# A change to a kernel

A Trainium2 kernel in raw Bass. Each change is traced through the code before it is run; then its result is given, and at the end why.

## The inputs

From the reference program:

~~~python
kernel_name = 'mk_conv_attn_hybrid_d2_conv_nhwc768_r4_7e7bc7'
~~~

The reference program's inputs, by name, type and shape:

~~~text
x: float32 [8, 32, 32, 192]
L0_conv_qkv_w: float32 [192, 576]
L0_conv_qkv_b: float32 [576]
L0_conv_proj_w: float32 [192, 192]
L0_conv_proj_b: float32 [192]
L0_conv_rel_pos_h: float32 [63, 16]
L0_conv_rel_pos_w: float32 [63, 16]
L1_attn_Wq: float32 [192, 192]
L1_attn_bq: float32 [192]
L1_attn_Wk: float32 [192, 192]
L1_attn_bk: float32 [192]
L1_attn_Wv: float32 [192, 192]
L1_attn_bv: float32 [192]
L1_ffn_W1: float32 [16, 192, 192]
L1_ffn_b1: float32 [16, 192]
L1_ffn_W2: float32 [16, 192, 192]
L1_ffn_b2: float32 [16, 192]
L1_ffn_Wg: float32 [16, 192]
L1_ffn_bg: float32 [16]
~~~

## The kernel

This version passes the check below. Parts that the changes do not touch are left out, as marked.

~~~python
from contextlib import ExitStack
import concourse.bass as bass
import numpy as np
from concourse import mybir
F32 = mybir.dt.float32
F16 = mybir.dt.float16
I32 = mybir.dt.int32
ALU = mybir.AluOpType
ACT = mybir.ActivationFunctionType
AX = mybir.AxisListType
P = 128
B, HI, WI, C = 8, 32, 32, 192
L = HI * WI
T = B * L
NH, HD = 12, 16
GH = 4
NG = NH // GH
STEPS = B * NG
CC = C // 2
KT = L // P
QH = L // 512
VW = 2 * HD
REL = HI + WI
PAIR = 2 * L
ROUNDS = T // PAIR
NCH = 3
GROUPS = 32
MAXSCALE = 64.0
E_N = 16
def make_identity(nc, pool, ident, done):
    nc.gpsimd.memset(ident[:, :], 0.0).then_inc(done, 1)
    pool.wait_ge(done, 1)
    nc.gpsimd.affine_select(out=ident[:, :], in_=ident[:, :], compare_op=ALU.not_equal, fill=1.0,
# ... lines 34 to 44 stand in the diff
    PER_BLK = HALVES // BLK
    MAXBLK = BLK - 3
    EARLY = PER_BLK * (BLK - MAXBLK)
    ITERS = STEPS // 2
    with ExitStack() as ctx:
        def sb(n, shape, dt):
            return ctx.enter_context(nc.sbuf_tensor(f"{name}_{n}", shape, dt))
        def sem(n):
            return ctx.enter_context(nc.semaphore(f"{name}_{n}"))
        if rel:
            A = [[sb(f"qrows{i}_{c}", [KR, GH, L], F16) for c in range(NA)] for i in range(2)]
            K = [sb(f"krows{i}", [KR, GH, L], F16) for i in range(2)]
            AM = [head.AM, [sb(f"qmax1_{h}", [P, 2, L], F16) for h in range(2)]]
        else:
            A = [[sb(f"qrows{i}", [KR, GH, L], F16)] for i in range(2)]
            K = [sb(f"krows{i}", [KR, GH, L], F16) for i in range(2)]
            AM = [head.AM, [sb("qmax1", [P, 2, L], F16)] * 2]
        KM = [head.KM, sb("kmax1", [P, 2, L], F16)]
        V = [sb(f"v{i}", [P, KT, GH, VW], F32) for i in range(2)]
        PT = sb("probs", [P, 2, GH, 512], F32)
# ... lines 65 to 70 stand in the diff
        psR = ctx.enter_context(nc.psum_tensor(f"{name}_psR", [P, 3, 512], F32))
        psO = ctx.enter_context(nc.psum_tensor(f"{name}_psO", [P, 512], F32))
        const_done = sem("const_done")
        const_dma = sem("const_dma")
        const_km = [head.const_km, sem("const_km1")]
        loaded = [sem(f"loaded{i}") for i in range(2)]
        loadedm = [head.loadedm, sem("loadedm1")]
        relrow = [sem(f"relrow{c}") for c in range(2)]
        mrow = sem("mrow")
        scores = sem("scores")
        exped = sem("exped")
# ... lines 82 to 87 stand in the diff
        paced = sem("paced")
        stored = [sem(f"stored{i}") for i in range(QH)]
# ... lines 90 to 146 stand in the diff
        def qk_pair(s, part, kind, r):
            return QK[s, part, kind].rearrange("(r p d) t -> r d p t", p=2, r=2)[r]
        def rel_w(s, half):
            return RL[s, half].rearrange("(k h) t -> k h t", h=GH)
# ... lines 151 to 157 stand in the diff
            def load_rel(s, buf, c, half):
                w, h = QR + WI * half, RH + 4 * half
                pool.dma_start(A[buf][c][w:w + WI, :, :], rel_w(s, half)).then_inc(loaded[buf], 16)
                if half == 0:
                    pool.dma_start(A[buf][c][RH:RH + 8, :, :], RLH[s, c].rearrange("i (k h) t -> (i k) h t", h=GH))\
                        .then_inc(loaded[buf], 16)
            def load_values(s, buf, part):
                x = slice(KT // 2 * part, KT // 2 * part + KT // 2)
                pool.dma_start(V[buf][:, x, :, :], VN[s][:, x, :, :]).then_inc(loaded[buf], 16)
            def load_max_terms(s, buf, r, n):
                of = slice(64 * r + HD * n, 64 * r + HD * n + HD)
                pool.dma_start(AM[buf][0][of, :, :], qk_pair(s, TERMS[n][0], 0, r)).then_inc(loadedm[buf], 16)
                pool.dma_start(KM[buf][of, :, :], qk_pair(s, TERMS[n][1], 1, r)).then_inc(loadedm[buf], 16)
            def load_max_rel(s, buf, r, half):
                am, at = AM[buf][half], 64 * r
                if half == 1:
                    pool.dma_start(am[at:at + HD, :, :], qk_pair(s, 0, 0, r)).then_inc(loadedm[buf], 16)
                pool.dma_start(am[at + HD:at + HD + WI, :, :],
                               RL[s, 0].rearrange("(k r p) t -> r k p t", p=2, r=2)[r]).then_inc(loadedm[buf], 16)
# ... lines 177 to 236 stand in the diff
                nc.sync.sem_inc(stored[qh], 16)
            def every(rows, n):
                k, t = rows.shape
                return rows.rearrange("k (o t) -> k o t", o=1).to_broadcast([k, n, t])
            for r in range(2 if rel else 0):
                at = 64 * r + HD
                sp.dma_start(KM[1][at:at + WI, :, :], every(onehot_dram[HI:REL, :], 2)).then_inc(const_km[1], 16)
                for half in range(2):
                    cols = slice(512 * half, 512 * half + 512)
                    sp.dma_start(KM[1][at + WI:64 * r + 64, :, cols],
                                 every(onehot_dram[16 * half:16 * half + 16, cols], 2)).then_inc(const_km[1], 16)
            for i in range(2):
                if rel:
                    kh = bass.AP(onehot_dram.tensor, onehot_dram.offset, [[L, 4], [4 * L + P, KT], [1, P]])
                    for half in range(2):
                        w, h = QR + WI * half, RH + 4 * half
                        sp.dma_start(K[i][w:w + WI, :, :], every(onehot_dram[HI:REL, :], GH)).then_inc(const_dma, 16)
# ... lines 254 to 262 stand in the diff
                if early is not None and u == 0 and not first:
                    early.tokens(sp, (i - 1) * early.per, ROUNDS * PAIR // P - (ITERS - 2) * early.per if last else early.per)
                for blk in range(BLK):
                    if rel and blk % KT < KT - 2:
                        rel_rows(s, u, blk + 2)
                    if early is not None and first and blk % 5 == 3:
                        sp.wait_ge(pvdone, s * PVS + blk + 2)
                        early.weights(sp, u, blk // 5)
                    if early is not None and last and u == 0 and blk == 6:
                        for qh in range(QH):
                            sp.wait_ge(stored[qh], 16 + 16 * 2 * NG)
# ... lines 274 to 287 stand in the diff
                for u in range(2):
                    step(i, u, JOBS, base_of(i), False, False)
            for u in range(2):
                step(ITERS - 1, u, JOBS_LAST, base_of(ITERS - 1), False, True)
            for qh in range(QH):
# ... lines 293 to 306 stand in the diff
                else:
                    pe.wait_ge(otc, halves + QH * j[1] + j[2] + 2)
                    for qt in range(4):
                        mm = nc.tensor.transpose(psR[:, slot, P * qt:P * qt + P],
                                                 OT[:, j[2], P * qt:P * qt + P], ident[:, :])
# ... lines 312 to 323 stand in the diff
                if kt == 0:
                    pe.wait_ge(otc, halves + qh + 1)
                for h in range(GH):
# ... lines 327 to 463 stand in the diff
            for u in range(2):
                step(ITERS - 1, u, JOBS_LAST, base_of(ITERS - 1), slot_of)
def project(nc, name, first, IN, W, CONST, QK, VN, head, RL=None, RLH=None, ON=None, X2=None):
    NT = PAIR // P
    assert NCH == 3
    RX = 8
    EPS = 1e-5
    with ExitStack() as ctx:
        def sb(n, shape, dt=F32):
            return ctx.enter_context(nc.sbuf_tensor(f"{name}_{n}", shape, dt))
        def ps(n, shape):
            return ctx.enter_context(nc.psum_tensor(f"{name}_{n}", shape, F32))
        def sem(n):
            return ctx.enter_context(nc.semaphore(f"{name}_{n}"))
        def stored():
            return [sb(f"half{i}", [P, NCH, PAIR], F16) for i in range(2)], sb("v", [P, NT, NH, VW])
        if not first:
            HL, VT = stored()
            X = sb("x", [P, NT, C])
        XN = sb("xnT", [CC, 2, PAIR])
        QF = sb("qk", [P, NCH, PAIR])
        if first:
            X = sb("xT", [CC, 2, PAIR])
        else:
            O = sb("attn", [P, NT, C])
            XM = sb("xm", [P, NT, C])
        WQK = sb("wqk", [CC, 2, 2 * C])
        WV = sb("wv", [CC, 2, C])
        BV2 = sb("bv", [P, 2 * C])
        if first:
            RT = sb("relT", [P, 2, 2 * HI - 1, GH])
            RTS = [sb(f"relThalf{i}", [P, 2, 2 * HI - 1, GH], F16) for i in range(2)]
        if first:
            HL, VT = stored()
        BQK = sb("bqk", [P, NCH])
        SC = sb("sc", [P, NCH])
        psQ = ps("psQ", [P, 2, 512])
        psV = ps("psV", [P, 2, 512])
        psR = ps("psR", [P, 4, 512])
        PROJ = [psV[:, 0, :], psV[:, 1, :], psR[:, 0, :], psR[:, 1, :]]
        wload = sem("wload")
        tload = sem("tload")
        preset = sem("preset")
        xload = sem("xload")
# ... lines 508 to 517 left out
        if first:
# ... lines 519 to 525 left out
            HALF = sb("half", [CC, 4])
            RS = sb("rstd", [CC, 4])
            split = sem("split")
            RH = [[sb(f"rel{g}_{i}", [P, 2, PAIR], F16) for i in range(2)] for g in range(NG)]
# ... lines 530 to 542 left out
        else:
            OTs = sb("attnT", [CC, 2, 2, P])
            WP = sb("wproj", [CC, 2, C])
# ... lines 546 to 549 left out
            HALF = sb("half", [P, NT])
# ... lines 551 to 566 left out
        def rel_views(g, half, hw, x0, bank):
            src = psR[:, bank, :].rearrange("p (b x y) -> p b x y", b=2, x=RX)
            dst = RH[g][half][:, hw, :].rearrange("p (b h w) -> p b h w", b=2, h=HI)
# ... lines 570 to 573 left out
        def store_values(engine, j, done):
            engine.wait_ge(vt, j * (NT // 2) + NT // 2 + 2)
            engine.sem_inc(gate, 1)
            for b in range(2):
                for g in range(NG):
                    engine.dma_start(VN[j * (2 * NG) + (b * NG + g)],
                                     VT[:, b * KT:b * KT + KT, GH * g:GH * g + GH, :]).then_inc(done, 16)
        def store_rows(engine, j, groups):
            engine.wait_ge(rlo, j * NR + (NR // NG if groups[0] == 0 else NR) + 4)
            engine.sem_inc(gate, 1)
            for g in groups:
                for half in range(2):
                    for b in range(2):
                        engine.dma_start(RLH[j * (2 * NG) + (b * NG + g)].rearrange("x i c t -> i x c t")[half],
                                         RH[g][half][:, 0, b * L:b * L + L]).then_inc(rst, 16)
        def store_columns(engine, j, groups, done):
            engine.wait_ge(rlo, j * NR + (2 * NR // NG if groups[0] == 0 else NR) + 4)
            engine.sem_inc(gate, 1)
            for g in groups:
                for half in range(2):
                    for b in range(2):
                        engine.dma_start(RL[j * (2 * NG) + (b * NG + g), half],
                                         RH[g][half][:, 1, b * L:b * L + L]).then_inc(done, 16)
        block = ctx.enter_context(nc.Block())
        @block.sync
        def _(sp):
# ... lines 600 to 608 left out
            if first:
                sp.dma_start(G[:, :], CONST["group"]).then_inc(wload, 16)
                sp.wait_ge(preset, 3)
                for r in range(2):
                    for h in range(GH):
                        for hw in range(2):
                            row = 64 * r + HD * h
# ... lines 616 to 659 left out
        def _(pool):
# ... lines 661 to 699 left out
        def _(pe):
# ... lines 701 to 706 left out
            def turn_attn(i, j):
# ... lines 708 to 712 left out
                for c in range(2):
                    mm = nc.tensor.transpose(psQ[0:CC, i % 2, P * c:P * c + P], O[:, i, CC * c:CC * c + CC], ident[:, :])
                mm.then_inc(otp, 1)
            def proj(i, j):
                pe.wait_ge(ots, j * NT + i + 3)
                pe.wait_ge(x2, j * NT + i + 1)
                for c in range(2):
                    mm = nc.tensor.matmul(PROJ[i % 4][:, 0:C], OTs[:, i % 2, c, :], WP[:, c, :], start=(c == 0), stop=(c == 1))
                mm.then_inc(pps, 1)
            def turn_x(i, j):
# ... lines 723 to 725 left out
                for c in range(2):
                    mm = nc.tensor.transpose(psR[0:CC, 2 + i % 2, P * c:P * c + P], XM[:, i, CC * c:CC * c + CC],
                                             ident[:, :])
                mm.then_inc(xtp, 1)
            def round_of(j, last):
# ... lines 731 to 742 left out
                for m in range(NCH):
                    for q in range(PAIR // 512):
# ... lines 745 to 747 left out
                        for c in range(2):
                            mm = nc.tensor.matmul(psQ[:, n % 2, :], WQK[:, c, P * m:P * m + P],
# ... lines 750 to 755 left out
                for t in range(NT):
# ... lines 757 to 760 left out
                    for c in range(2):
                        mm = nc.tensor.matmul(psV[:, t // 2 % 2, C * (t % 2):C * (t % 2) + C],
# ... lines 763 to 767 left out
                if first:
                    for n in range(0, NR, 2):
# ... lines 770 to 778 left out
                        for x in range(RX):
                            for i, (part, of) in enumerate(((0, 0), (0, 1), (1, 0))):
                                for side in range(2):
# ... lines 782 to 792 left out
                                    mm = nc.tensor.matmul(o[:, :, x, :], table.rearrange("p k h -> p (k h)"),
# ... lines 794 to 854 left out
        def _(dve):
# ... lines 856 to 921 left out
            def low_half(j, m, tokens=slice(0, PAIR)):
                dve.wait_ge(hi, j * NCH + m + 1)
                dve.wait_ge(qkst, j * 192 + 16)
                half = nc.vector.scalar_tensor_tensor(HL[1][:, m, tokens], QF[:, m, tokens], SC[:, m:m + 1],
# ... lines 926 to 988 left out
        def sb(n, shape, dt=F32):
            return ctx.enter_context(nc.sbuf_tensor(f"{name}_{n}", shape, dt))
        def ps(n, shape):
            return ctx.enter_context(nc.psum_tensor(f"{name}_{n}", shape, F32))
        def sem(n):
            return ctx.enter_context(nc.semaphore(f"{name}_{n}"))
# ... lines 995 to 1000 left out
        HALF = sb("half", [P, NT, 1])
# ... lines 1002 to 1018 left out
        TRI = sb("before", [P, P])
        ONE = sb("ones", [P, P])
        ident = sb("ident", [P, P])
        FILL = sb("empty", [P, LIST // P], I32)
# ... lines 1023 to 1190 left out
            def normalise(r):
                X, at = XR[:, tiles(r), :], r * NM
                dve.wait_ge(oload[r % 2], r // 2 * 96 + 96)
                for b in range(2):
                    x = X[:, KT * b:KT * b + KT, 0:C].rearrange("p t (g c) -> p t g c", g=NG)
                    ins = nc.vector.tensor_tensor(x, x, Os[r % 2][:, b].rearrange("p g t c -> p t g c"), ALU.add)
                ins.then_inc(x3, 1)
                dve.wait_ge(x3, r + 1)
                for t in range(NT):
                    ins = nc.vector.bn_stats(ST[:, t, :], X[:, t, 0:C])
                ins.then_inc(nm, 1)
                dve.wait_ge(nm, at + 1)
                for t in range(NT):
                    ins = nc.vector.bn_aggr(MV[:, t, :], ST[:, t, :])
                ins.then_inc(nm, 1)
                dve.wait_ge(nm, at + 2)
                if r >= 1:
                    dve.wait_ge(rsq, r)
                nc.vector.tensor_copy(X[:, :, C:C + 1], MV[:, :, 0:1]).then_inc(nm, 1)
                nc.vector.tensor_scalar(VE[:, :, :], MV[:, :, 1:2], EPS, None, ALU.add).then_inc(nm, 1)
# ... lines 1211 to 1258 left out
            def step(at, ins):
                ins.then_inc(fin, 1)
                dve.wait_ge(fin, at)
# ... lines 1262 to 1289 left out
        def sb(n, shape, dt=F32):
            return ctx.enter_context(nc.sbuf_tensor(f"{name}_{n}", shape, dt))
        def ps(n, shape):
            return ctx.enter_context(nc.psum_tensor(f"{name}_{n}", shape, F32))
        def sem(n):
            return ctx.enter_context(nc.semaphore(f"{name}_{n}"))
# ... lines 1296 to 1312 left out
        free = sem("free")
# ... lines 1314 to 1442 left out
    def __init__(self, nc, ctx, name, rel, QK, RL, RLH, onehot):
        def sb(n, shape, dt):
            return ctx.enter_context(nc.sbuf_tensor(f"{name}_{n}", shape, dt))
        def sem(n):
            return ctx.enter_context(nc.semaphore(f"{name}_{n}"))
        self.rel, self.QK, self.RL, self.RLH, self.onehot = rel, QK, RL, RLH, onehot
        self.AM = [sb(f"qmax0_{h}", [P, 2, L], F16) for h in range(2)] if rel else [sb("qmax0", [P, 2, L], F16)] * 2
        self.KM = sb("kmax0", [P, 2, L], F16)
        self.MX = sb("halfmax0", [P, GH * KT, 2], F32)
        self.MC = sb("rowmax", [P, GH * KT], F32)
        self.MT = sb("rowmaxT", [GH * KT, P], F16)
        self.ident = sb("ident", [P, P], F32)
        self.loadedm = sem("loadedm0")
        self.const_km = sem("const_km0")
        self.qkst, self.vst, self.xst = sem("qkst"), sem("vst"), sem("xst")
        self.last = sem("last")
        self.XST = ROUNDS * 384 - 192 + 16 if rel else ROUNDS * 64 + 16
        self.LAST = 96 + (192 if rel else 0)
# ... lines 1461 to 1468 left out
        def every(rows, n):
            k, t = rows.shape
            return rows.rearrange("k (o t) -> k o t", o=1).to_broadcast([k, n, t])
        KM, onehot = self.KM, self.onehot
# ... lines 1473 to 1501 left out
    per = 6
    XDONE = 16 * (STEPS // 2 - 1)
    WDONE = 16 * 6
    def __init__(self, nc, ctx, X2, weights):
        self.X = ctx.enter_context(nc.sbuf_tensor("f_x", [P, T // P, CM], F32))
        self.W = [ctx.enter_context(nc.sbuf_tensor(f"f_w{i}", [CC + 1, 2, E_N, C], F32)) for i in (1, 2)]
        self.O = ctx.enter_context(nc.sbuf_tensor("f_attn", [P, 2, NG, KT, GH * HD], F32))
        self.xl = ctx.enter_context(nc.semaphore("f_xl"))
        self.ol = ctx.enter_context(nc.semaphore("f_ol"))
        self.wl = ctx.enter_context(nc.semaphore("f_wl"))
        self.X2, self.given = X2, weights
# ... lines 1513 to 1565 left out
    rows = np.arange(NCH)[None, :] * P + np.arange(P)[:, None]
# ... lines 1567 to 1597 left out
~~~

## The check

Each version is built for the chip and then run in the instruction-level simulator with its race detector on. The run must end, and the outputs must be finite and agree with the reference within bounds. A version can fail by a data race, a semaphore race, a deadlock, NaN or inf, wrong values, a read of memory that it has not written, or a refusal by the build. The simulator fills memory that was never written with NaN and refuses most reads of bytes that still belong to an earlier tile.

## Change 1, to the kernel above

~~~diff
--- before.py
+++ after.py
@@ -34,11 +34,14 @@
                             base=0, pattern=[[-1, P]], channel_multiplier=1).then_inc(done, 1)
 def attention(nc, name, rel, scale, QK, RL, RLH, VN, OD, onehot_dram, head, early=None):
     QR = (3 if rel else 4) * HD
-    R = QR + (2 * WI if rel else 0)
+    R = QR + 2 * WI
     RH = R + 1
-    KR = RH + (8 if rel else 0)
+    KR = RH + 8 if rel else 64 + 2 * HD + 1
     NA = 2 if rel else 1
     MR = 64
+    TOP, BOTTOM = (slice(0, 64), slice(64, KR)) if rel else (slice(0, 2 * HD + 1), slice(64, KR))
+    MAXROWS = ((0, R), (1, R)) if rel else ((0, 2 * HD), (0, 64 + 2 * HD))
+    MAXPART = MAXSCALE if rel else 2 * MAXSCALE
     BLK = QH * KT
     UNITS = GH * KT
     HALVES = 2 * UNITS
@@ -65,6 +68,7 @@
         MX = [head.MX, sb("halfmax1", [P, UNITS, 2], F32)]
         MC, MT, ident = head.MC, head.MT, head.ident
         OT = sb("outT", [P, QH, 512], F32)
+        OB = sb("outTurned", [P, 4 * GH, VW], F32)
         RC = sb("recip", [P, 4 * GH, 1], F32)
         OS = sb("out", [P, QH, 4 * GH, HD], F32)
         psS = ctx.enter_context(nc.psum_tensor(f"{name}_psS", [P, 4, 512], F32))
@@ -82,6 +86,8 @@
         pvdone = sem("pvdone")
         ring_full = sem("ring_full")
         ring_free = sem("ring_free")
+        copied = sem("copied")
+        normed = sem("normed")
         maxed = sem("maxed")
         otc = sem("otc")
         recips = sem("recips")
@@ -90,57 +96,68 @@
         TERMS = ((0, 0), (0, 1), (1, 0)) if rel else ((0, 0), (0, 1), (1, 0), (1, 1))
         NLOAD = ((NA + 1) * 3 + NA * 3 + 2) if rel else 2 * 4 + 2
         NLOADM = 2 * (2 + 2 + 3) if rel else 2 * 2 * 4
-        NROW = NA
-        CONSTS = 16 * 2 * (11 if rel else 1)
+        NROW = len(MAXROWS)
+        CONSTS = 16 * 2 * (11 if rel else 2)
         NREL = 6
-        SCORES, PVS, HALFS = 2 * BLK, BLK, QH
+        SCORES, PVS = GH * BLK, BLK
+        def max_of(j):
+            r, half, p, qt = j % 2, j // 2 % 2, j // 4 % 2, j // 8
+            return r, half, p, qt, r * 16 + p * 8 + qt
         def jobs_of(u, first, last):
-            after = [[] for _ in range(BLK + 1)]
+            before, after = [[] for _ in range(BLK + 1)], [[] for _ in range(BLK + 1)]
             for blk in range(BLK):
                 offset, j = (1, EARLY + PER_BLK * blk) if blk < MAXBLK else (2, PER_BLK * (blk - MAXBLK))
                 if not (last and u + offset >= 2):
-                    after[blk] += [("max", j + i, offset) for i in range(PER_BLK)]
+                    before[blk] += [("max", j + i, offset) for i in range(2)]
+                    after[blk] += [("max", j + i, offset) for i in range(2, PER_BLK)]
             if not (last and u == 1):
-                after[MAXBLK].insert(2, ("rows",))
+                after[MAXBLK].append(("rows",))
             after[KT + 2].append(("back", 0, 0))
             if not (first and u == 0):
                 after[2].append(("back", -1, 1))
             if last and u == 1:
                 after[BLK].append(("back", 0, 1))
-            return after
-        FIRST = [("max", j, 0) for j in range(HALVES)] + [("rows",)] + [("max", j, 1) for j in range(EARLY)]
-        PROLOGUE = len(FIRST)
+            return before, after
+        class Ring:
+            def __init__(self, restart, empty):
+                self.restart, self.empty, self.kinds, self.maxes, self.others = restart, empty, [], 0, 0
+            def add(self, j):
+                n, is_max = len(self.kinds), j[0] == "max"
+                at = (n, self.maxes, self.others, j, self.slot_free(n))
+                self.kinds.append((is_max, self.maxes if is_max else self.others))
+                self.maxes += is_max
+                self.others += not is_max
+                return at
+            def slot_free(self, n):
+                last = n - 2 if self.restart and n < 2 else n - 3
+                if last < 0:
+                    return None if self.empty else (True, last + 1)
+                is_max, count = self.kinds[last]
+                return is_max, count + 1
         def number(first, last):
-            at, out = 0, []
+            ring, out = Ring(not first, False), []
             for u in range(2):
-                after = []
-                for js in jobs_of(u, first, last):
-                    after.append([(at + n, j) for n, j in enumerate(js)])
-                    at += len(js)
-                out.append(after)
-            return out, at
+                before, after = jobs_of(u, first, last)
+                out.append([([ring.add(j) for j in a], [ring.add(j) for j in b]) for a, b in zip(before, after)])
+            return out, (len(ring.kinds), ring.maxes, ring.others)
+        prologue = Ring(False, True)
+        FIRST = [prologue.add(j) for j in [("max", j, 0) for j in range(HALVES)] + [("max", j, 1) for j in range(2)] +
+                 [("rows",)] + [("max", j, 1) for j in range(2, EARLY)]]
+        BASE0 = (len(FIRST), prologue.maxes, prologue.others)
         JOBS_FIRST, N_FIRST = number(True, False)
         JOBS, N_BODY = number(False, False)
         JOBS_LAST, _ = number(False, True)
-        BASE0 = PROLOGUE
-        BASE1 = PROLOGUE + N_FIRST
+        BASE1 = tuple(x + y for x, y in zip(BASE0, N_FIRST))
+        assert N_BODY[0] % 3 == 2
         def base_of(i):
-            return BASE1 + (i - 1) * N_BODY
+            return tuple(x + (i - 1) * y for x, y in zip(BASE1, N_BODY))
         def slot_of(n):
             return n % 3
-        def slot_free(n):
-            return n + 2 if n < 2 else n + 1
-        assert N_BODY % 3 == 2
-        SHIFT = (1 - (BASE1 - 1)) % 3
+        SHIFT = (1 - (BASE1[0] - 1)) % 3
         def first_slot(m):
             return (m + SHIFT) % 3
-        def back_number(jobs, u, which, qh):
-            return next(n for js in jobs[u] for n, j in js if j[0] == "back" and j[1] == which and j[2] == qh)
-        def rows_number(jobs, u):
-            return next(n for n, j in jobs[u][MAXBLK] if j[0] == "rows")
-        def max_of(j):
-            r, half, p, qt = j % 2, j // 2 % 2, j // 4 % 2, j // 8
-            return r, half, p, qt, r * 16 + p * 8 + qt
+        def other_number(jobs, u, job):
+            return next(at[2] for a, b in jobs[u] for at in a + b if at[3] == job)
         block = ctx.enter_context(nc.Block())
         def qk(s, part, kind):
             return QK[s, part, kind].rearrange("(h d) t -> d h t", h=GH)
@@ -151,7 +168,8 @@
         @block.gpsimd
         def _(pool):
             def load_terms(s, buf, n):
-                at = slice(HD * n, HD * n + HD)
+                first = HD * n if rel else HD * (n % 2) + 64 * (n // 2)
+                at = slice(first, first + HD)
                 for c in range(NA):
                     pool.dma_start(A[buf][c][at, :, :], qk(s, TERMS[n][0], 0)).then_inc(loaded[buf], 16)
                 pool.dma_start(K[buf][at, :, :], qk(s, TERMS[n][1], 1)).then_inc(loaded[buf], 16)
@@ -177,60 +195,73 @@
                 pool.dma_start(am[at + HD + WI:at + 64, :, :],
                                RLH[s].rearrange("x i (k r p) t -> i r x k (p t)", p=2, r=2)[0, r, 4 * half:4 * half + 4])\
                     .then_inc(loadedm[buf], 16)
-            def load_maxima(s, buf, blk):
+            def load_maxima(s, buf, n):
                 if rel:
-                    if blk == 0:
-                        load_max_terms(s, buf, 0, 0)
-                        load_max_terms(s, buf, 1, 0)
-                    elif blk < 5:
-                        load_max_rel(s, buf, blk % 2, (blk - 1) // 2)
-                elif blk < 8:
-                    load_max_terms(s, buf, blk % 2, blk // 2)
-            def load(s, buf, blk):
+                    if n < 2:
+                        load_max_terms(s, buf, n, 0)
+                    elif n < 6:
+                        load_max_rel(s, buf, n % 2, (n - 2) // 2)
+                elif n < 8:
+                    load_max_terms(s, buf, n % 2, n // 2)
+            def load(s, buf, n):
                 if rel:
-                    if blk in (5, 6, 7):
-                        load_terms(s, buf, blk - 5)
-                    elif blk in (8, 9, 10, 11):
-                        load_rel(s, buf, blk % 2, (blk - 8) // 2)
-                elif blk in (8, 9, 10, 11):
-                    load_terms(s, buf, blk - 8)
-                if blk in (12, 13):
-                    load_values(s, buf, blk - 12)
+                    if n < 3:
+                        load_terms(s, buf, n)
+                    elif n < 7:
+                        load_rel(s, buf, n % 2, (n - 3) // 2)
+                elif n < 4:
+                    load_terms(s, buf, n)
+                if n in (7, 8):
+                    load_values(s, buf, n - 7)
+            def normalise(steps, qh):
+                pool.wait_ge(recips, steps * QH + qh + 1)
+                pool.wait_ge(stored[qh], steps * 16 + 16)
+                nc.gpsimd.tensor_tensor(OS[:, qh, :, :], OB[:, :, 0:HD], RC[:, :, :].to_broadcast([P, 4 * GH, HD]),
+                                        ALU.mult).then_inc(normed, 1)
             make_identity(nc, pool, ident, const_done)
-            for blk in range(12):
-                load(0, 0, blk)
-            for blk in range(BLK):
-                load_maxima(1, 1, blk)
+            for n in range(7):
+                load(0, 0, n)
+            for n in range(8):
+                load_maxima(1, 1, n)
             head.wait_projected(pool)
-            for blk in range(12, BLK):
-                load(0, 0, blk)
-            pool.wait_ge(ring_free, HALVES + 4)
-            def step(s, u, last):
+            for n in range(7, 9):
+                load(0, 0, n)
+            pool.wait_ge(ring_full, HALVES)
+            def step(s, u, first, last):
                 for blk in range(BLK):
                     pool.wait_ge(pvdone, s * PVS + blk + 2)
                     nc.gpsimd.sem_inc(paced, 1)
-                    if not last:
+                    if blk == 4 and not first:
+                        normalise(s - 1, 1)
+                    if blk == KT + 4:
+                        normalise(s, 0)
+                    if not last and blk < 8:
                         load_maxima(s + 2, u, blk)
-                    load(s + 1, 1 - u, blk)
-            with pool.Fori(0, ITERS - 1) as i:
+                    if 4 <= blk < 13 and not (last and u == 1):
+                        load(s + 1, 1 - u, blk - 4)
+            for u in range(2):
+                step(u, u, u == 0, False)
+            with pool.Fori(1, ITERS - 1) as i:
                 for u in range(2):
-                    step(2 * i + u, u, False)
-            step(STEPS - 2, 0, True)
+                    step(2 * i + u, u, False, False)
+            for u in range(2):
+                step(STEPS - 2 + u, u, False, True)
+            normalise(STEPS - 1, 1)
         @block.sync
         def _(sp):
-            def row_of_maxima(buf, free):
-                sp.wait_ge(ring_free, free)
-                for c in range(NA):
-                    sp.dma_start(A[buf][c][R:R + 1, :, :].rearrange("o h (t q) -> o (h t) q", q=P), MT[:, :])\
+            def row_of_maxima(buf, done):
+                sp.wait_ge(copied, done)
+                for c, row in MAXROWS:
+                    sp.dma_start(A[buf][c][row:row + 1, :, :].rearrange("o h (t q) -> o (h t) q", q=P), MT[:, :])\
                       .then_inc(mrow, 16)
             def rel_rows(s, buf, blk):
                 c, kt, qh = blk % 2, blk % KT, blk // KT
-                sp.wait_ge(scores, s * SCORES + 2 * (blk - 2) + 2)
+                sp.wait_ge(scores, s * SCORES + GH * (blk - 2) + GH)
                 cols = slice(512 * qh, 512 * qh + 512)
                 sp.dma_start(A[buf][c][RH:RH + 8, :, cols],
                              RLH[s, kt].rearrange("i (k h) t -> (i k) h t", h=GH)[:, :, cols]).then_inc(relrow[c], 16)
-            def store(s, qh, base, n):
-                sp.wait_ge(ring_free, base + n + 4)
+            def store(s, qh):
+                sp.wait_ge(normed, s * QH + qh + 1)
                 sp.dma_start(OD[s][:, 4 * qh:4 * qh + 4, :],
                              OS[:, qh, :, :].rearrange("p (t h) d -> p t (h d)", t=4)).then_inc(stored[qh], 16)
             for qh in range(QH):
@@ -254,9 +285,10 @@
                         for hd in range(GH):
                             sp.dma_start(K[i][h:h + 4, hd, :].rearrange("k (x t) -> k x t", t=P), kh)\
                               .then_inc(const_dma, 16)
-                sp.dma_start(K[i][R:R + 1, :, :], every(onehot_dram[REL:REL + 1, :], GH)).then_inc(const_dma, 16)
+                for row in sorted({row for _, row in MAXROWS}):
+                    sp.dma_start(K[i][row:row + 1, :, :], every(onehot_dram[REL:REL + 1, :], GH)).then_inc(const_dma, 16)
             head.wait_projected(sp)
-            row_of_maxima(0, HALVES + 4)
+            row_of_maxima(0, 1)
             def step(i, u, jobs, base, first, last):
                 s = 2 * i + u
                 more = not (last and u == 1)
@@ -274,14 +306,14 @@
                     if early is not None and last and u == 0 and blk in range(6, 12):
                         sp.wait_ge(pvdone, s * PVS + blk + 2)
                         early.attn(sp, OD, blk - 6)
-                    if blk == 4 and not (first and u == 0):
-                        store(s - 1, 1, base, back_number(jobs, u, -1, 1))
-                    if blk == KT + 4:
-                        store(s, 0, base, back_number(jobs, u, 0, 0))
+                    if blk == 6 and not (first and u == 0):
+                        store(s - 1, 1)
+                    if blk == KT + 6:
+                        store(s, 0)
                 if more:
-                    row_of_maxima(1 - u, base + rows_number(jobs, u) + 4)
+                    row_of_maxima(1 - u, base[2] + other_number(jobs, u, ("rows",)) + 1)
                 else:
-                    store(s, 1, base, back_number(jobs, u, 0, 1))
+                    store(s, 1)
             for u in range(2):
                 step(0, u, JOBS_FIRST, BASE0, True, False)
             with sp.Fori(1, ITERS - 1) as i:
@@ -293,14 +325,16 @@
                 sp.wait_ge(stored[qh], 16 * STEPS + 16)
         @block.tensor
         def _(pe):
-            def job(jn, j, base, slot, free, buf, halves, rows):
-                pe.wait_ge(ring_free, base + free)
+            def job(at, base, slot, buf, halves, rows):
+                _, _, _, j, free = at
+                if free is not None:
+                    pe.wait_ge(*((ring_free, base[1] + free[1]) if free[0] else (copied, base[2] + free[1])))
                 if j[0] == "max":
                     r, half, p, qt, _ = max_of(j[1])
                     b = (buf + j[2]) % 2
-                    at = slice(64 * r, 64 * r + MR)
-                    mm = nc.tensor.matmul(psR[:, slot, :], AM[b][half][at, p, P * qt:P * qt + P],
-                                          KM[b][at, p, 512 * half:512 * half + 512], start=True, stop=True)
+                    of = slice(64 * r, 64 * r + MR)
+                    mm = nc.tensor.matmul(psR[:, slot, :], AM[b][half][of, p, P * qt:P * qt + P],
+                                          KM[b][of, p, 512 * half:512 * half + 512], start=True, stop=True)
                 elif j[0] == "rows":
                     pe.wait_ge(maxed, rows + 1)
                     mm = nc.tensor.transpose(psR[0:UNITS, slot, 0:P], MC[:, :], ident[:, :])
@@ -312,12 +346,13 @@
                 mm.then_inc(ring_full, 1)
             def scores_pair(buf, kt, qh, pair, n, pairs):
                 pe.wait_ge(exped, pairs + n + 1)
-                for j in range(2):
-                    keys, queries = slice(P * kt, P * kt + P), slice(512 * qh, 512 * qh + 512)
+                keys, queries = slice(P * kt, P * kt + P), slice(512 * qh, 512 * qh + 512)
+                for j, rows, part in ((0, TOP, 0), (1, BOTTOM, 0), (1, TOP, 1), (0, BOTTOM, 1)):
                     h = 2 * pair + j
-                    mm = nc.tensor.matmul(psS[:, (2 * n + j) % 4, :], K[buf][:, h, keys], A[buf][kt % NA][:, h, queries],
-                                          start=True, stop=True)
-                mm.then_inc(scores, 1)
+                    mm = nc.tensor.matmul(psS[:, (2 * n + j) % 4, :], K[buf][rows, h, keys], A[buf][kt % NA][rows, h, queries],
+                                          start=(part == 0), stop=(part == 1))
+                    if part == 1:
+                        mm.then_inc(scores, 1)
             def pv(buf, blk, blks, halves):
                 kt, qh = blk % KT, blk // KT
                 pe.wait_ge(exped, 2 * (blks + blk + 1) + 2)
@@ -327,137 +362,135 @@
                     mm = nc.tensor.matmul(psO[32 * h:32 * h + 32, :], V[buf][:, kt, h, :], PT[:, blk % 2, h, :],
                                           start=(kt == 0), stop=(kt == KT - 1))
                 mm.then_inc(pvdone, 1)
-            def step(i, u, jobs, base, first, last, slot, free):
+            def step(i, u, jobs, base, first, last, slot):
                 s = 2 * i + u
                 blks, halves = s * BLK, s * QH
-                pe.wait_ge(mrow, s * (16 * NROW) + 16 * NROW)
-                pe.wait_ge(loaded[u], i * (16 * NLOAD) + 16 * NLOAD)
                 for blk in range(BLK):
                     kt, qh = blk % KT, blk // KT
+                    before, after = jobs[u][blk]
                     if blk == MAXBLK and not last:
                         pe.wait_ge(loadedm[u], i * (16 * NLOADM) + 32 * NLOADM)
+                    for at in before:
+                        job(at, base, slot(at[0]), u, halves, s + 1)
+                    if blk == 0:
+                        pe.wait_ge(mrow, s * (16 * NROW) + 16 * NROW)
+                        pe.wait_ge(loaded[u], i * (16 * NLOAD) + 16 * NLOAD)
                     if rel and kt >= 2:
                         pe.wait_ge(relrow[blk % 2], s * (16 * NREL) + 16 * (3 * qh + kt // 2))
-                    js = jobs[u][blk]
-                    def some(part):
-                        for jn, j in part:
-                            job(jn, j, base, slot(jn), free(jn), u, halves, s + 1)
-                    def last_pv():
-                        if blk >= 1:
-                            pv(u, blk - 1, blks, halves)
-                        elif not (first and u == 0):
-                            pv(1 - u, BLK - 1, blks - BLK, halves - QH)
                     scores_pair(u, kt, qh, 0, 2 * blk, 2 * blks)
                     scores_pair(u, kt, qh, 1, 2 * blk + 1, 2 * blks)
-                    some(js[:2])
-                    last_pv()
-                    some(js[2:])
+                    for at in after:
+                        job(at, base, slot(at[0]), u, halves, s + 1)
+                    if blk >= 1:
+                        pv(u, blk - 1, blks, halves)
+                    elif not (first and u == 0):
+                        pv(1 - u, BLK - 1, blks - BLK, halves - QH)
                 if last and u == 1:
                     pv(u, BLK - 1, blks, halves)
-                    for jn, j in jobs[u][BLK]:
-                        job(jn, j, base, slot(jn), free(jn), u, halves, s + 1)
+                    for at in jobs[u][BLK][1]:
+                        job(at, base, slot(at[0]), u, halves, s + 1)
             pe.wait_ge(const_done, 2)
             if rel:
                 pe.wait_ge(const_km[0], 16 * 6)
             pe.wait_ge(loadedm[0], 16 * NLOADM)
-            for n, j in enumerate(FIRST):
-                if n == HALVES + 1:
+            for at in FIRST:
+                if at[0] == HALVES:
                     pe.wait_ge(loadedm[1], 16 * NLOADM)
                     if rel:
                         pe.wait_ge(const_km[1], 16 * 6)
-                job(n, j, 0, first_slot(n), n + 1, 0, 0, 0)
+                job(at, (0, 0, 0), first_slot(at[0]), 0, 0, 0)
             pe.wait_ge(const_dma, CONSTS)
             for u in range(2):
-                step(0, u, JOBS_FIRST, BASE0, True, False, lambda n: first_slot(BASE0 + n), lambda n: n + 1)
+                step(0, u, JOBS_FIRST, BASE0, True, False, lambda n: first_slot(BASE0[0] + n))
             with pe.Fori(1, ITERS - 1) as i:
                 for u in range(2):
-                    step(i, u, JOBS, base_of(i), False, False, slot_of, slot_free)
+                    step(i, u, JOBS, base_of(i), False, False, slot_of)
             for u in range(2):
-                step(ITERS - 1, u, JOBS_LAST, base_of(ITERS - 1), False, True, slot_of, slot_free)
+                step(ITERS - 1, u, JOBS_LAST, base_of(ITERS - 1), False, True, slot_of)
         @block.scalar
         def _(act):
             head.wait_projected(act)
             nc.scalar.sem_inc(exped, 2)
             nc.scalar.sem_inc(otc, 1)
-            def copy_out(s, qh, before):
+            def copy_out(s, qh):
                 act.wait_ge(pvdone, s * PVS + KT * (qh + 1) + 2)
-                if before is not None:
-                    act.wait_ge(ring_free, before + 4)
                 nc.scalar.copy(OT[:, qh, :], psO[:, :]).then_inc(otc, 1)
-            def step(i, u, first, last, before):
+            def other(at, base, slot, s):
+                n, _, _, j, _ = at
+                act.wait_ge(ring_full, base[0] + n + 1)
+                if j[0] == "rows":
+                    if s is not None:
+                        act.wait_ge(mrow, s * (16 * NROW) + 16 * NROW)
+                    nc.scalar.activation(MT[:, :], psR[0:UNITS, slot, 0:P], ACT.Copy, scale=-1.0 / MAXPART).then_inc(copied, 1)
+                else:
+                    half = s * QH + j[1] * QH + j[2]
+                    act.wait_ge(normed, half)
+                    nc.scalar.copy(OB[:, :, :].rearrange("p x v -> p (x v)"), psR[:, slot, :]).then_inc(copied, 1)
+            def step(i, u, jobs, base, first, last, slot):
                 s = 2 * i + u
-                for n in range(2 * BLK):
-                    blk, pair = n // 2, n % 2
-                    act.wait_ge(scores, s * SCORES + n + 1)
-                    act.wait_ge(pvdone, s * PVS + blk + 1)
-                    b0 = 2 * n % 4
-                    nc.scalar.activation(PT[:, blk % 2, 2 * pair:2 * pair + 2, :], psS[:, b0:b0 + 2, :], ACT.Exp,
-                                         scale=scale).then_inc(exped, 1)
-                    if n == 1 and not (first and u == 0):
-                        copy_out(s - 1, 1, before(u - 1, 1))
-                    if n == 2 * KT + 1:
-                        copy_out(s, 0, before(u, 0))
+                for blk in range(BLK):
+                    for at in jobs[u][blk - 1][1] if blk > 0 else []:
+                        if at[3][0] != "max":
+                            other(at, base, slot(at[0]), s)
+                    for pair in range(2):
+                        n = 2 * blk + pair
+                        act.wait_ge(scores, s * SCORES + 2 * n + 2)
+                        act.wait_ge(pvdone, s * PVS + blk + 1)
+                        b0 = 2 * n % 4
+                        nc.scalar.activation(PT[:, blk % 2, 2 * pair:2 * pair + 2, :], psS[:, b0:b0 + 2, :], ACT.Exp,
+                                             scale=scale).then_inc(exped, 1)
+                    if blk == 0 and not (first and u == 0):
+                        copy_out(s - 1, 1)
+                    if blk == KT:
+                        copy_out(s, 0)
                 if last and u == 1:
-                    copy_out(s, 1, before(u, 1))
-            def before_first(u, qh):
-                if u == 0:
-                    return None
-                return BASE0 + back_number(JOBS_FIRST, 0, 0, 0) if qh == 0 else BASE0 + back_number(JOBS_FIRST, 1, -1, 1)
-            def before_in(base, prior, prior_jobs, jobs):
-                def f(u, qh):
-                    if qh == 0:
-                        return base + back_number(jobs, 0, 0, 0) if u == 1 else prior + back_number(prior_jobs, 1, 0, 0)
-                    if u == -1:
-                        return prior + back_number(prior_jobs, 1, -1, 1)
-                    return base + back_number(jobs, u, -1, 1)
-                return f
+                    copy_out(s, 1)
+                    for at in jobs[u][BLK][1]:
+                        other(at, base, slot(at[0]), s)
+            for at in FIRST:
+                if at[3][0] == "rows":
+                    other(at, (0, 0, 0), first_slot(at[0]), None)
             for u in range(2):
-                step(0, u, True, False, before_first)
-            step_1 = before_in(base_of(1), BASE0, JOBS_FIRST, JOBS)
+                step(0, u, JOBS_FIRST, BASE0, True, False, lambda n: first_slot(BASE0[0] + n))
+            with act.Fori(1, ITERS - 1) as i:
+                for u in range(2):
+                    step(i, u, JOBS, base_of(i), False, False, slot_of)
             for u in range(2):
-                step(1, u, False, False, step_1)
-            with act.Fori(2, ITERS - 1) as i:
-                for u in range(2):
-                    step(i, u, False, False, before_in(base_of(i), base_of(i - 1), JOBS, JOBS))
-            for u in range(2):
-                step(ITERS - 1, u, False, True,
-                     before_in(base_of(ITERS - 1), base_of(ITERS - 2), JOBS, JOBS_LAST))
+                step(ITERS - 1, u, JOBS_LAST, base_of(ITERS - 1), False, True, slot_of)
         @block.vector
         def _(dve):
             nc.vector.sem_inc(pvdone, 2)
-            nc.vector.sem_inc(ring_free, 3)
-            def job(jn, j, base, slot, buf, steps):
-                dve.wait_ge(ring_full, base + jn + 1)
-                if j[0] == "max":
-                    r, half, p, qt, unit = max_of(j[1])
-                    mx = MX[(buf + j[2]) % 2]
-                    nc.vector.tensor_reduce(mx[:, unit, half:half + 1], psR[:, slot, :], AX.X, ALU.max)\
-                        .then_inc(ring_free, 1)
-                    if j[1] == HALVES - 1:
-                        dve.wait_ge(ring_free, base + jn + 4)
-                        nc.vector.tensor_tensor(MC[:, :], mx[:, :, 0], mx[:, :, 1], ALU.max).then_inc(maxed, 1)
-                elif j[0] == "rows":
-                    if steps is not None:
-                        dve.wait_ge(mrow, steps * (16 * NROW) + 16 * NROW)
-                    nc.vector.tensor_scalar(MT[:, :], psR[0:UNITS, slot, 0:P], -1.0 / MAXSCALE, None, ALU.mult)\
-                        .then_inc(ring_free, 1)
-                else:
-                    qh, half = j[2], steps * QH + j[1] * QH + j[2]
-                    o = psR[:, slot, :].rearrange("p (x v) -> p x v", v=VW)
-                    dve.wait_ge(ring_free, base + jn + 3)
-                    nc.vector.reciprocal(RC[:, :, :], o[:, :, HD:HD + 1]).then_inc(recips, 1)
-                    dve.wait_ge(recips, half + 1)
-                    dve.wait_ge(stored[qh], steps * 16 + (16 * j[1] + 16))
-                    nc.vector.tensor_tensor(OS[:, qh, :, :], o[:, :, 0:HD], RC[:, :, :].to_broadcast([P, 4 * GH, HD]),
-                                            ALU.mult).then_inc(ring_free, 1)
-            for n, j in enumerate(FIRST):
-                job(n, j, 0, first_slot(n), 0, None)
+            def maximum(at, base, slot, buf):
+                n, d, _, j, _ = at
+                r, half, p, qt, unit = max_of(j[1])
+                mx = MX[(buf + j[2]) % 2]
+                dve.wait_ge(ring_full, base[0] + n + 1)
+                nc.vector.tensor_reduce(mx[:, unit, half:half + 1], psR[:, slot, :], AX.X, ALU.max).then_inc(ring_free, 1)
+                if j[1] == HALVES - 1:
+                    dve.wait_ge(ring_free, base[1] + d + 1)
+                    nc.vector.tensor_tensor(MC[:, :], mx[:, :, 0], mx[:, :, 1], ALU.max).then_inc(maxed, 1)
+            def reciprocals(at, base, s):
+                half = s * QH + at[3][1] * QH + at[3][2]
+                dve.wait_ge(copied, base[2] + at[2] + 1)
+                dve.wait_ge(normed, half)
+                nc.vector.reciprocal(RC[:, :, :], OB[:, :, HD:HD + 1]).then_inc(recips, 1)
+            for at in FIRST:
+                if at[3][0] == "max":
+                    maximum(at, (0, 0, 0), first_slot(at[0]), 0)
             def step(i, u, jobs, base, slot):
-                for js in jobs[u]:
-                    for jn, j in js:
-                        job(jn, j, base, slot(jn), u, 2 * i + u)
+                for blk, (before, after) in enumerate(jobs[u]):
+                    for at in before:
+                        maximum(at, base, slot(at[0]), u)
+                    for at in jobs[u][blk - 1][1] if blk > 0 else []:
+                        if at[3][0] == "back":
+                            reciprocals(at, base, 2 * i + u)
+                    for at in after:
+                        if at[3][0] == "max":
+                            maximum(at, base, slot(at[0]), u)
+                for at in jobs[u][BLK][1]:
+                    reciprocals(at, base, 2 * i + u)
             for u in range(2):
-                step(0, u, JOBS_FIRST, BASE0, lambda n: first_slot(BASE0 + n))
+                step(0, u, JOBS_FIRST, BASE0, lambda n: first_slot(BASE0[0] + n))
             with dve.Fori(1, ITERS - 1) as i:
                 for u in range(2):
                     step(i, u, JOBS, base_of(i), slot_of)
~~~

### Trace

1. Hunks in order.
 - Constants: `R`, `KR`, `TOP`/`BOTTOM`, `MAXROWS`, `MAXPART`.
 - New SBUF `OB` [128,16,32] F32, 2048 bytes; new semaphores `copied`, `normed`.
 - `NROW`, `CONSTS`, `SCORES`; job lists split into before/after; `Ring` numbers maxes and others separately.
 - Pool: operand rows moved, load schedule packed, `normalise` moved from Vector, last step added.
 - Sync: `row_of_maxima` waits `copied`, `store` waits `normed`, more constant rows.
 - Tensor: per-slot waits; each score is now two matmuls in `psS`; `pv` follows the jobs.
 - Scalar: takes `rows` and `back` out of `psR`. Vector: keeps maxima and reciprocals.

2. Operand rows. With rel, QR=48, R=112, RH=113, KR=121; TOP is 0..63 and BOTTOM 64..120. Terms fill 0..47, columns 48..111, the maximum row 112, row data 113..120. Without rel, KR=97; terms 0,1 fill 0..31 and terms 2,3 fill 64..95, with maximum rows 32 and 96. TOP reads 0..32 and BOTTOM 64..96, so unwritten rows 33..63 are never read. Two rows scaled by 1/128 give the one old 1/64 contribution.

3. DMA totals. `CONSTS`: rel has 2*(2*(1+4)+1)=22 DMAs, matching 2*11; the other has 2*2. `NLOAD` rel: 3 terms*3=9, n=3..6 give 2+2+1+1=6, values 2, total 17 as declared; non-rel 8+2=10. `NLOADM` rel: 4 for terms plus 2+2+3+3=14; non-rel 8*2=16. `mrow` rises by 32 per step, equal to 16*NROW. All close.

4. Do packed loads overwrite live operands? `load_maxima(s + 2, u, blk)` begins at blk 0. AM[u] was last read in step s-1, blk 12, as j=12+48+3=63; Pool has `pvdone >= s*PVS+2`, which follows those reads. At s=0, `ring_full >= 64` covers the first 64 maxima, the readers of AM[0]. AM[u] is next read at blk 13, after `loadedm[u]`. A/K/V of 1-u are loaded from blk 4, after step s-1's last pv. No overlap appears.

5. Ring. UNITS=32, HALVES=64, PER_BLK=4, EARLY=12, MAXBLK=13. The prologue has 64+12+1=77 jobs; a normal step 64+1+2=67; the body 134, and 134%3=2. BASE1[0]=77+133=210, SHIFT=2, and job 209 has slot 211%3=1, as the restart needs. At restart, job 0 uses slot 0, last held by -2, waiting base[1]-1; job 1 waits base[1]; job 2 also waits base[1], later than its real predecessor -3. The last prior jobs are maxima, so the counts are right. Job n>=3 waits for the consumer of n-3 by kind. In the final step the backs follow M,M,M,R and wait M, M, R in turn.

6. Can the Scalar/Vector/Pool chain deadlock? At s=1, back(-1,1) is issued in blk 2 and its half is 1. Scalar takes it at blk 3 with `normed >= 1`, supplied by Pool in step 0 blk 12. `copied` permits the reciprocal, then `recips >= 2` permits Pool at blk 4. Sync stores at blk 6 after `normed >= 2`. Back(0,0), half 2, is read at Scalar blk 11 and needs exactly that normed value. For the final half, Tensor blk 16 follows the last copy_out; Scalar, Vector, then Pool's trailing normalise finish it. `rows` of blk 13 is consumed at Scalar's blk 14 start, before Tensor's third later job needs its slot. No cycle.

7. Who protects OB, RC, OS and OT? Scalar rewrites OB, and Vector RC, only after `normed >= half`. Pool multiplies after recips, whose Vector producer waited for copied. OS waits for stored s*16+16. The removed `before` wait on OT is covered: Scalar already waited on `ring_full` for the previous back of that half, which completes after Tensor's read. Pool's new multiply has only SBUF operands, as GpSimd requires.

8. Score synchronisation. Both part-1 matmuls increment `scores`, so a pair adds 2 and a block 4. Scalar's `s*SCORES + 2*n + 2` and Sync's `GH*(blk-2)+GH` match. Each `start=True` clears its own bank, and its partner later adds there; accumulation flags are sound.

9. Is the bank protected between the two row groups? For n=0 the new tuple issues: TOP to bank 0, BOTTOM to bank 1, TOP to bank 1, BOTTOM to bank 0. Stationary slices begin at partition 0 or 64, with 64/57 rows in rel and 33/33 otherwise, hence different row tiles. The old matmul used one row span per bank.

10. Concurrent work follows. The first TOP and first BOTTOM use separate row groups and may run together, starting about 4 ns apart. The third (TOP, bank 1) queues behind the first's row group; the second (BOTTOM, bank 1) ends after the first. Their writes of bank 1, all four quadrants, can overlap. The Trainium skill's "PSUM — Partial Sum Buffer" page states that different row tiles may not access one bank at once and that software must synchronise them; it measures errors for this pattern.

11. Does queue order close it? The only wait in `scores_pair` is `pe.wait_ge(exped, pairs + n + 1)` before all four. None lies between instruction two and three, and `scores` is not waited on by Tensor. MATMULs complete in issue order, but that does not stop two in-flight row tiles from using the bank in the same cycle. The max jobs do not share this pattern: reuse of a `psR` slot waits for its consumer. The middle pairs use banks 2,3 then 0,1 and repeat it; the last step does too.

12. Space: PSUM remains 4+3+1=8 banks. OB is 2 KiB; other live tensors are partly left out, so no SBUF total is formed.

13. The counters, slots and hand-over chain close. The one open place is `(1, BOTTOM, 0)` followed by `(1, TOP, 1)` in one bank with no semaphore between, met in the first score pair of every attention. The forecast is a bank conflict between those Tensor writes. The doubt left is whether the detector treats same-queue row tiles as ordered; if so, nothing else found would fail.

Verdict before the run: it fails with a data race (chance of passing: 45 in 100).

### Result

The version failed with a data race.

~~~text
PsumBankConflict: PSUM bank conflict (core 0): PE WRITE(a1_psS) and the earlier PE WRITE(a1_psS) both use PSUM bank 1, partitions 0-31, and nothing orders them: the earlier instruction is PE instruction #2617 and engine PE is only synchronized with PE instructions through #2612. PSUM collision: two Tensor Engine matmuls from different row tiles (stationary operands at SBUF partitions 64 and 0, tiling mode 64x128) write the same PSUM bank quadrant (partitions 0-127 and 0-127) without ordering. The PE array runs different row tiles of one tiling mode concurrently; on trn2 this is NRT error 1004 (PSUM_COLLISION) at 4 or more fp32 columns per matmul and silently wrong sums at 1-2 columns.
Prior Instruction I-3764 :  PE Matmult out=[dt.float32@a1_psS_set+512:[[2048, 128], [1, 512]]] in=[dt.float16@a1_qrows0_0_set+263168:[[4096, 57], [1, 512]], dt.float16@a1_krows0_set+263168:[[4096, 57], [1, 128]]] start_tensor_calc=True stop_tensor_calc=False tile_size=(64, 128) tile_position=(64, 0) 
Current Instruction I-3765 :  PE Matmult out=[dt.float32@a1_psS_set+512:[[2048, 128], [1, 512]]] in=[dt.float16@a1_qrows0_0_set+1024:[[4096, 64], [1, 512]], dt.float16@a1_krows0_set+1024:[[4096, 64], [1, 128]]] start_tensor_calc=False stop_tensor_calc=True tile_size=(64, 128) tile_position=(0, 0)  update:S[a1_scores]++1
~~~

## Trying a fix

Steps 9 to 11 found it: I-3764 is the `(1, BOTTOM, 0)` write at row 64, I-3765 the `(1, TOP, 1)` write at row 0, both in bank 1 of `a1_psS`. A repair must make Tensor wait for both part-0 matmuls before either part-1 matmul; bank 0 has the same gap.

~~~diff
--- before.py
+++ after.py
@@ -89,4 +89,5 @@
         copied = sem("copied")
         normed = sem("normed")
+        parted = sem("parted")
         maxed = sem("maxed")
         otc = sem("otc")
@@ -350,8 +351,9 @@
                 for j, rows, part in ((0, TOP, 0), (1, BOTTOM, 0), (1, TOP, 1), (0, BOTTOM, 1)):
                     h = 2 * pair + j
+                    if (j, part) == (1, 1):
+                        pe.wait_ge(parted, 2 * (pairs + n) + 2)
                     mm = nc.tensor.matmul(psS[:, (2 * n + j) % 4, :], K[buf][rows, h, keys], A[buf][kt % NA][rows, h, queries],
                                           start=(part == 0), stop=(part == 1))
-                    if part == 1:
-                        mm.then_inc(scores, 1)
+                    mm.then_inc(scores if part == 1 else parted, 1)
             def pv(buf, blk, blks, halves):
                 kt, qh = blk % KT, blk // KT
~~~

Each pair adds 2 to `parted`, and pairs are numbered by `pairs + n`, so the wait counts exactly both opening matmuls. Banks 0 and 1, or 2 and 3, are then ordered, while each part still puts its two row tiles in different banks. Reuse of a bank keeps its `exped` wait, and `scores` counts are unchanged. The new risks are one more semaphore per attention and a later fault that this early stop hid; the hand-over chain, recounted, shows none. Chance of passing: 83 in 100.

The patched version passed the check.

The pass confirms that with the `parted` wait no pair's four writes conflict, in banks 0 and 1 or in 2 and 3, and that no later fault showed; the patched version was not run on a chip. It cures the fault and keeps the split into row groups. It gives up any overlap between a pair's opening and closing matmuls. Bank sharing forbids it only for the two matmuls of one bank: `(0, TOP, 0)` and `(1, TOP, 1)` write different banks, and so do `(1, BOTTOM, 0)` and `(0, BOTTOM, 1)`. The "must" of the repair above is therefore stricter than the rule, which asks only that each bank's opening matmul has finished before its closing one. The printed code shows no other place to mend.

## Why change 1 failed

The deciding rule is in the message and on the Trainium skill's "PSUM — Partial Sum Buffer" page: row tiles of one tiling mode may run together and must not access one bank and quadrant at once, and software has to synchronise them. In-order start and completion does not prevent the overlap. Before the change one matmul per bank covered the whole contraction, and `exped` guarded reuse. A chip would be harmed: the skill page measured error 1004 for two row tiles at 4 or more fp32 columns, and these write 512 (this kernel on a chip: not run).

The trace in hindsight. The forecast was right. Steps 9 to 11 decided it and hold: the banks, the row starts and the single `exped` wait ahead of all four matmuls. The operand offsets in the message (1024 and 64*4096+1024) are head 1 with the first keys and queries, a first score pair as step 13 said. Step 13's "one open place" is narrow: `(0, TOP, 0)` and `(0, BOTTOM, 1)` also write one bank from two row tiles with no semaphore between, and the order recurs in every pair. Its doubt, whether same-queue row tiles count as ordered, is settled: they do not. The skill page cited in step 10 had already said so for the chip, so the stated chance was too high. The patched version leaves the row layout, the ring and the hand-over of steps 2 to 7 as changed, and passes, so its run agrees with that reasoning.

To carry over. When a change splits a matmul's contraction into slices that fall in different row tiles of one tiling mode, here at partitions 0 and 64, list bank and row tile for each matmul in issue order, and require that a semaphore wait, direct or through another engine, or an explicit drain covers the earlier matmul's completion before a different row tile of that mode writes the same bank and quadrant, even within one accumulation group on one queue.
